# A change to a kernel

A Trainium2 kernel in Tile for eight cores. Each change is traced through the code before it is run; then its result is given, and at the end why.

## The inputs

From the reference program:

~~~python
kernel_name = 'mk_xattn_ffn_d1_seqx_r2_e29240'
~~~

The reference program's inputs, by name, type and shape, before any split over the cores:

~~~text
x: bfloat16 [16, 224, 512]
ctx_1024: bfloat16 [16, 750, 512]
L0_xattn_Wq: bfloat16 [512, 512]
L0_xattn_bq: bfloat16 [512]
L0_xattn_Wk: bfloat16 [512, 512]
L0_xattn_bk: bfloat16 [512]
L0_xattn_Wv: bfloat16 [512, 512]
L0_xattn_bv: bfloat16 [512]
L0_xattn_Wo: bfloat16 [512, 512]
L0_xattn_bo: bfloat16 [512]
L0_ffn_w_gate: bfloat16 [1408, 512]
L0_ffn_w_up: bfloat16 [1408, 512]
L0_ffn_w_down: bfloat16 [512, 1408]
~~~

## The kernel

This version passes the check below.

~~~python
import math
from contextlib import ExitStack
from concourse import bass, mybir
from concourse.masks import make_identity
from concourse.kernels.custom_comms.mesh import tile_mesh_allgather_device
BF = mybir.dt.bfloat16
F32 = mybir.dt.float32
I16 = mybir.dt.int16
I32 = mybir.dt.int32
A = mybir.AluOpType
AF = mybir.ActivationFunctionType
AX = mybir.AxisListType
NB, SQ, SK, D = 2, 224, 750, 512
TP = 112
KP = 125
NKT = 6
I = 1408
IH = 704
GROUPS = [list(range(8))]
SLOT = I + 6 * 128
LOOK = 3
SAFE = 2.0 ** 60
def input_shard_spec():
    all8 = ("core_a", "core_b", "hbm")
    quad = ("core_a", "core_b")
    return {
        "x": (all8, None, None),
        "ctx_1024": (all8, None, None),
        "L0_ffn_w_gate": ("hbm", quad),
        "L0_ffn_w_up": ("hbm", quad),
        "L0_ffn_w_down": (quad, "hbm"),
    }
def bcast(ap, n):
    return ap.unsqueeze(2).broadcast_to([ap.shape[0], ap.shape[1], n])
def kernel(tc, ins, outs):
    nc = tc.nc
    out = outs[0]
    PS = bass.MemoryType.PSUM
    with ExitStack() as stack:
        open_pool = lambda **k: stack.enter_context(tc.tile_pool(**k))
        cp = open_pool(name="const", bufs=1)
        wp = open_pool(name="work", bufs=2)
        psS = open_pool(name="pS", bufs=2, space=PS)
        psA = open_pool(name="pA", bufs=1, space=PS)
        psG = open_pool(name="pG", bufs=3, space=PS)
        early = ExitStack()
        ep = early.enter_context(tc.tile_pool(name="early", bufs=1))
        wnat = {}
        ctx = [ep.tile([KP, NKT, D], BF, name=f"ctx{b}") for b in range(NB)]
        xs = [cp.tile([TP, 2, D], BF, name=f"xin{b}") for b in range(NB)]
        def load_w(name, eng):
            t = ep.tile([128, 4, D], BF, name=f"nat_{name}")
            eng.dma_start(out=t[:], in_=ins[f"L0_xattn_{name}"][:, :].rearrange("(o p) c -> p o c", p=128))
            wnat[name] = t
        cview = [ins["ctx_1024"][b].rearrange("(t p) d -> p t d", p=KP) for b in range(NB)]
        xview = [ins["x"][b].rearrange("(t p) d -> p t d", p=TP) for b in range(NB)]
        for t in range(0, NKT, 2):
            nc.sync.dma_start(out=ctx[0][:, t:t + 2, :], in_=cview[0][:, t:t + 2, :])
        nc.scalar.dma_start(out=xs[0][:], in_=xview[0])
        load_w("Wk", nc.scalar)
        load_w("Wq", nc.sync)
        bias_nat = cp.tile([16, 128], BF, name="bias_nat")
        for i, n in enumerate(("bq", "bk", "bv", "bo")):
            nc.gpsimd.dma_start(
                out=bias_nat[4 * i:4 * i + 4, :], in_=ins[f"L0_xattn_{n}"].rearrange("(o p) -> o p", p=128)
            )
        bo_row = cp.tile([1, D], BF, name="bo_row")
        nc.gpsimd.dma_start(out=bo_row[:], in_=ins["L0_xattn_bo"].rearrange("(o p) -> o p", o=1))
        load_w("Wv", nc.sync)
        W = ep.tile([128, I + IH], BF, name="Wffn")
        wg, wu, wd = ins["L0_ffn_w_gate"], ins["L0_ffn_w_up"], ins["L0_ffn_w_down"]
        Wgu = W[:, 0:I].rearrange("p (t c) -> p t c", c=128)
        nc.sync.dma_start(out=Wgu[:, 0:5, :], in_=wg[0:640, :].rearrange("(t p) c -> p t c", p=128))
        nc.sync.dma_start(out=Wgu[0:64, 5, :], in_=wg[640:704, :])
        nc.sync.dma_start(out=Wgu[64:128, 5, :], in_=wu[0:64, :])
        nc.sync.dma_start(out=Wgu[:, 6:11, :], in_=wu[64:704, :].rearrange("(t p) c -> p t c", p=128))
        nc.sync.dma_start(out=W[:, I:I + IH], in_=wd[:, :])
        nc.sync.dma_start(out=ctx[1][:], in_=cview[1])
        nc.sync.dma_start(out=xs[1][:], in_=xview[1])
        load_w("Wo", nc.sync)
        ident = cp.tile([128, 128], BF, name="ident")
        make_identity(nc, ident[:])
        ones = cp.tile([128, 32], BF, name="ones")
        nc.vector.memset(ones[:], 1.0)
        ones_row = cp.tile([1, 128], BF, name="ones_row")
        nc.vector.memset(ones_row[:], 1.0)
        ones_f = cp.tile([128, 1], F32, name="ones_f")
        nc.vector.memset(ones_f[:], 1.0)
        mhalf = cp.tile([128, 2], F32, name="mhalf")
        nc.vector.memset(mhalf[:], -0.5)
        def evac(o, i, eng):
            if eng == "v":
                nc.vector.tensor_copy(o, i)
            else:
                nc.scalar.copy(o, i)
        WT = {}
        def transpose_w(name, pairs, eng):
            if name not in WT:
                WT[name] = cp.tile([128, 4, D], BF, name=f"T_{name}")
            t = WT[name]
            for o in pairs:
                ps = psG.tile([128, 4, 2, 128], BF, name="g")
                for o2 in range(2):
                    for c in range(4):
                        nc.tensor.transpose(ps[:, c, o2, :], wnat[name][:, o + o2, c * 128:(c + 1) * 128], ident[:])
                evac(t[:, :, o * 128:(o + 2) * 128], ps[:].rearrange("p c o k -> p c (o k)"), eng)
        ctxT = cp.tile([128, 4, NB * SK], BF, name="ctxT")
        def transpose_ctx(b, t, eng):
            ps = psG.tile([128, 4, 2, 128], BF, name="g")
            for t2 in range(2):
                for c in range(4):
                    nc.tensor.transpose(ps[:, c, t2, :KP], ctx[b][:, t + t2, c * 128:(c + 1) * 128], ident[:KP, :KP])
            evac(
                ctxT[:, :, b * SK + t * KP: b * SK + (t + 2) * KP].rearrange("p c (t k) -> p c t k", k=KP),
                ps[:, :, :, :KP], eng,
            )
        def layernorm(src, dst, n):
            st = wp.tile([TP, n, 6], F32, name="ln_st")
            mv = wp.tile([TP, n, 2], F32, name="ln_mv")
            rs = wp.tile([TP, n], F32, name="ln_rs")
            nm = wp.tile([TP, n], F32, name="ln_nm")
            for t in range(n):
                nc.vector.bn_stats(st[:, t, :], src(t))
                nc.vector.bn_aggr(mv[:, t, :], st[:, t, :])
            nc.vector.tensor_scalar(rs[:], mv[:, :, 1], 1e-5, None, A.add)
            nc.gpsimd.tensor_tensor(rs[:], rs[:], mhalf[:TP, :n], A.pow)
            nc.vector.scalar_tensor_tensor(nm[:], mv[:, :, 0], -1.0, rs[:], A.mult, A.mult)
            for t in range(n):
                nc.scalar.activation(dst(t), src(t), AF.Identity, bias=nm[:, t:t + 1], scale=rs[:, t:t + 1])
        QT = cp.tile([128, 4, NB * SQ], BF, name="QT")
        KT = cp.tile([128, 4, NB * SK], BF, name="KT")
        V = cp.tile([KP, NB * NKT, D], BF, name="V")
        biasT = cp.tile([128, 16], F32, name="biasT")
        xnT = {}
        def norm_x(b, eng):
            xn = wp.tile([TP, 2, D], BF, name="xn")
            layernorm(lambda t: xs[b][:, t, :], lambda t: xn[:, t, :], 2)
            ps = psG.tile([128, 4, 2, TP], BF, name="g")
            for t in range(2):
                for c in range(4):
                    nc.tensor.transpose(ps[:, c, t, :], xn[:, t, c * 128:(c + 1) * 128], ident[:TP, :TP])
            xnT[b] = wp.tile([128, 4, 2 * TP], BF, name="xnT")
            evac(xnT[b][:], ps[:].rearrange("p c t k -> p c (t k)"), eng)
        def biased(o, i, bias, eng):
            if eng == "a":
                nc.scalar.activation(o, i, AF.Identity, bias=bias)
            else:
                nc.vector.tensor_scalar(o, i, bias, None, A.add)
        def proj_q(b, os, eng):
            for o in os:
                pq = psG.tile([128, SQ], F32, name="g")
                for c in range(4):
                    nc.tensor.matmul(pq[:], WT["Wq"][:, c, o * 128:(o + 1) * 128], xnT[b][:, c, :], start=(c == 0), stop=(c == 3))
                biased(QT[:, o, b * SQ:(b + 1) * SQ], pq[:], biasT[:, o:o + 1], eng)
        def proj_k(b, o, eng):
            for n in range(2):
                s = b * SK + n * 375
                pk = psG.tile([128, 375], F32, name="g")
                for c in range(4):
                    nc.tensor.matmul(pk[:], WT["Wk"][:, c, o * 128:(o + 1) * 128], ctxT[:, c, s:s + 375], start=(c == 0), stop=(c == 3))
                biased(KT[:, o, s:s + 375], pk[:], biasT[:, 4 + o:5 + o], eng)
        def proj_v(b, t, eng):
            i = b * NKT + t
            pv = psG.tile([KP, D], F32, name="g")
            for c in range(4):
                nc.tensor.matmul(pv[:], ctxT[:, c, i * KP:(i + 1) * KP], WT["Wv"][:, c, :], start=(c == 0), stop=(c == 3))
            evac(V[:, i, :], pv[:], eng)
        nblk = (I + IH) // 16
        every = cp.tile([128, 8, SLOT], BF, name="every")
        w_am = ep.tile([128, nblk], F32, name="w_am")
        w_sc = ep.tile([128, nblk], F32, name="w_sc")
        w_rs = ep.tile([128, nblk], F32, name="w_rs")
        Wfq = ep.tile([128, I + IH], BF, name="W_q")
        Wb = W[:, :].rearrange("p (b k) -> p b k", k=16)
        def quant_weights(j):
            n3 = 44
            sl = slice(j * n3, (j + 1) * n3)
            am, sc, rs = w_am[:, sl], w_sc[:, sl], w_rs[:, sl]
            nc.vector.tensor_reduce(am, Wb[:, sl, :], AX.X, A.max, apply_absolute_value=True)
            nc.vector.tensor_scalar(sc, am, 1.0 / 6.0, 1e-12, A.mult, A.max)
            nc.vector.reciprocal(rs, sc)
            nc.vector.tensor_scalar(rs, rs, 1.0 - 2.0 ** -20, None, A.mult)
            v = ep.tile([128, n3, 16], F32, name="w_v")
            e = ep.tile([128, n3, 16], F32, name="w_e")
            nc.gpsimd.tensor_tensor(v[:], Wb[:, sl, :], bcast(rs, 16), A.mult)
            nc.vector.tensor_scalar(e[:].bitcast(I32), v[:].bitcast(I32), 0x7F800000, None, A.bitwise_and)
            nc.gpsimd.tensor_scalar(e[:], e[:], 1.0, 1.5 * 2.0 ** 22, A.max, A.mult)
            nc.gpsimd.tensor_tensor(v[:], v[:], e[:], A.add)
            nc.gpsimd.tensor_tensor(v[:], v[:], e[:], A.subtract)
            nc.gpsimd.tensor_tensor(
                Wfq[:, j * 704:(j + 1) * 704].rearrange("p (b k) -> p b k", k=16), v[:], bcast(sc, 16), A.mult
            )
        def share_weights():
            send = ep.tile([128, SLOT], BF, name="send")
            nc.gpsimd.memset(send[:, I + 5 * 128:], 0.0)
            for t0 in range(0, 16, 8):
                ps = psG.tile([128, 8, 128], BF, name="g")
                for t in range(8):
                    nc.tensor.transpose(ps[:, t, :], Wfq[:, (t0 + t) * 128:(t0 + t + 1) * 128], ident[:])
                evac(send[:, t0 * 128:(t0 + 8) * 128], ps[:].rearrange("p t k -> p (t k)"), "v")
            ps = psG.tile([64, 128], BF, name="g")
            nc.tensor.transpose(ps[:], Wfq[:, 2048:2112], ident[:])
            evac(send[0:64, 2048:2176], ps[:], "v")
            tile_mesh_allgather_device(tc, every[:], send[:], "R p f -> S p R f", replica_groups=GROUPS)
        OT = cp.tile([128, 4, NB * SQ], BF, name="OT")
        chk = cp.tile([128, 8], F32, name="chk")
        sscale = 1.0 / math.sqrt(32.0)
        units = [(b, o, kp) for b in range(NB) for o in range(4) for kp in range(3)]
        ptiles = {}
        avt = {}
        def emit_s(u):
            b, o, kp = units[u]
            ptiles[u] = []
            for pr in range(2):
                s = psS.tile([128, 2, D], F32, name="s")
                for kk in range(2):
                    kt = b * NKT + 2 * kp + kk
                    for j in range(2):
                        h = 2 * pr + j
                        nc.tensor.matmul(
                            s[:KP, j, kk * SQ:(kk + 1) * SQ],
                            KT[32 * h:32 * h + 32, o, kt * KP:(kt + 1) * KP],
                            QT[32 * h:32 * h + 32, o, b * SQ:(b + 1) * SQ],
                            start=True, stop=True,
                        )
                p = wp.tile([KP, 2, 2, SQ], BF, name="P", bufs=2 * LOOK + 3)
                nc.scalar.activation(
                    p[:].rearrange("p j k q -> p j (k q)"), s[:KP, :, 0:2 * SQ], AF.Exp, scale=sscale
                )
                ptiles[u].append(p)
        def emit_av(u):
            b, o, kp = units[u]
            if kp == 0:
                avt[b, o] = psA.tile([128, 2, SQ], F32, name="av")
            av = avt[b, o]
            P = ptiles.pop(u)
            for kk in range(2):
                kt = 2 * kp + kk
                for which in range(2):
                    for h in range(4):
                        col = (o * 4 + h) * 32
                        lhsT = V[:, b * NKT + kt, col:col + 32] if which == 0 else ones[:KP, :]
                        nc.tensor.matmul(
                            av[32 * h:32 * h + 32, which, :], lhsT, P[h // 2][:, h % 2, kk, :],
                            start=(kt == 0 and which == 0), stop=(kt == NKT - 1), skip_group_check=True,
                        )
            if kp == 2:
                rec = wp.tile([128, SQ], F32, name="rec")
                scr = wp.tile([128, SQ], F32, name="scr", bufs=1)
                nc.vector.reciprocal(rec[:], av[:, 1, :])
                nc.vector.tensor_tensor(OT[:, o, b * SQ:(b + 1) * SQ], av[:, 0, :], rec[:], A.mult)
                nc.vector.tensor_tensor_reduce(
                    scr[:], av[:, 1, :], rec[:], 1.0, 0.0, A.add, A.max, chk[:, 4 * b + o:4 * b + o + 1]
                )
        flag = cp.tile([1, 1], I32, name="flag")
        def emit_flag():
            good = wp.tile([128, 8], F32, name="good", bufs=1)
            gsum = wp.tile([128, 1], F32, name="gsum", bufs=1)
            nc.vector.tensor_scalar(good[:], chk[:], SAFE, None, A.is_lt)
            nc.vector.tensor_reduce(gsum[:], good[:], AX.X, A.add)
            pf = psG.tile([1, 1], F32, name="g")
            nc.tensor.matmul(pf[:], gsum[:], ones_f[:], start=True, stop=True)
            nc.vector.tensor_copy(flag[:], pf[:])
        def safe_attention(sp):
            for b in range(NB):
                with tc.For_i(0, 4, 1) as o:
                    kst = sp.tile([128, SK], BF, name="kst")
                    qst = sp.tile([128, SQ], BF, name="qst")
                    vst = sp.tile([KP, NKT, 128], BF, name="vst")
                    nc.vector.tensor_copy(kst[:], KT[:, bass.ds(o, 1), b * SK:(b + 1) * SK].rearrange("p a c -> p (a c)"))
                    nc.vector.tensor_copy(qst[:], QT[:, bass.ds(o, 1), b * SQ:(b + 1) * SQ].rearrange("p a c -> p (a c)"))
                    nc.vector.tensor_copy(vst[:], V[:, b * NKT:(b + 1) * NKT, bass.ds(o * 128, 128)])
                    po = psA.tile([128, SQ], F32, name="av")
                    for h in range(4):
                        r = slice(32 * h, 32 * h + 32)
                        for t in range(2):
                            s = psS.tile([TP, 2, D], F32, name="s")
                            for n in range(2):
                                nc.tensor.matmul(
                                    s[:, n, 0:375], qst[r, t * TP:(t + 1) * TP], kst[r, n * 375:(n + 1) * 375],
                                    start=True, stop=True,
                                )
                            mx = sp.tile([TP, 1], F32, name="mx")
                            nc.vector.tensor_reduce(mx[:], s[:, :, 0:375], AX.XY, A.max)
                            nc.vector.tensor_scalar(mx[:], mx[:], -sscale, None, A.mult)
                            p = sp.tile([TP, SK], BF, name="p")
                            sm = sp.tile([TP, 1], F32, name="sm")
                            nc.scalar.activation(
                                p[:].rearrange("p (n c) -> p n c", n=2), s[:, :, 0:375], AF.Exp,
                                bias=mx[:], scale=sscale, accum_out=sm[:],
                            )
                            nc.vector.reciprocal(sm[:], sm[:])
                            nc.vector.tensor_scalar(p[:], p[:], sm[:], None, A.mult)
                            pt = psG.tile([KP, NKT, 128], BF, name="g")
                            for k in range(NKT):
                                nc.tensor.transpose(pt[:, k, :TP], p[:, k * KP:(k + 1) * KP], ident[:TP, :TP])
                            pT = sp.tile([KP, NKT, TP], BF, name="pT")
                            nc.vector.tensor_copy(pT[:], pt[:, :, :TP])
                            for k in range(NKT):
                                nc.tensor.matmul(
                                    po[r, t * TP:(t + 1) * TP], vst[:, k, r], pT[:, k, :],
                                    start=(k == 0), stop=(k == NKT - 1), skip_group_check=True,
                                )
                    nc.vector.tensor_copy(OT[:, bass.ds(o, 1), b * SQ:(b + 1) * SQ].rearrange("p a c -> p (a c)"), po[:])
        cvec = cp.tile([TP, D], F32, name="cvec")
        def bias_const():
            pc = psG.tile([TP, D], F32, name="g")
            bvr = wp.tile([128, 4, TP], BF, name="bvr", bufs=1)
            nc.gpsimd.tensor_copy(bvr[:], bcast(biasT[:, 8:12], TP))
            for c in range(4):
                nc.tensor.matmul(pc[:], bvr[:, c, :], WT["Wo"][:, c, :], start=(c == 0), stop=False)
            nc.tensor.matmul(pc[:], ones_row[:, :TP], bo_row[:], start=False, stop=True)
            evac(cvec[:], pc[:], "v")
        def quant(src, dst, nb, q_on_pool=True):
            n = nb * 16
            v3 = lambda t: t.rearrange("p (b k) -> p b k", k=16)
            am = wp.tile([TP, nb], F32, name="q_am", bufs=3)
            sc = wp.tile([TP, nb], F32, name="q_sc", bufs=3)
            rs = wp.tile([TP, nb], F32, name="q_rs", bufs=3)
            v = wp.tile([TP, n], BF, name="q_v", bufs=3)
            e = wp.tile([TP, n], BF, name="q_e", bufs=3)
            nc.vector.tensor_reduce(am[:], v3(src), AX.X, A.max, apply_absolute_value=True)
            nc.vector.tensor_scalar(sc[:], am[:], 1.0 / 6.0, 1e-12, A.mult, A.max)
            nc.vector.reciprocal(rs[:], sc[:])
            nc.gpsimd.tensor_tensor(v3(v[:]), v3(src), bcast(rs[:], 16), A.mult)
            nc.vector.tensor_scalar(e[:].bitcast(I16), v[:].bitcast(I16), 0x7F80, None, A.bitwise_and)
            nc.vector.tensor_scalar(e[:], e[:], 1.0, 96.0, A.max, A.mult)
            nc.vector.tensor_tensor(v[:], v[:], e[:], A.add)
            nc.vector.tensor_tensor(v[:], v[:], e[:], A.subtract)
            eng = nc.gpsimd if q_on_pool else nc.vector
            eng.tensor_tensor(v3(dst), v3(v[:]), bcast(sc[:], 16), A.mult)
        x1 = cp.tile([TP, 4, D], F32, name="x1")
        xqT = cp.tile([128, 4, 4 * TP], BF, name="xqT")
        def wo_ln(b):
            xn2 = wp.tile([TP, 2, D], BF, name="xn")
            xq = wp.tile([TP, 2, D], BF, name="xq")
            for t in range(2):
                g = 2 * b + t
                nc.gpsimd.tensor_tensor(x1[:, g, :], xs[b][:, t, :], cvec[:], A.add)
                po = psG.tile([TP, D], F32, name="g")
                for c in range(4):
                    nc.tensor.matmul(po[:], OT[:, c, g * TP:(g + 1) * TP], WT["Wo"][:, c, :], start=(c == 0), stop=(c == 3))
                nc.vector.tensor_tensor(x1[:, g, :], po[:], x1[:, g, :], A.add)
            layernorm(lambda t: x1[:, 2 * b + t, :], lambda t: xn2[:, t, :], 2)
            for t in range(2):
                quant(xn2[:, t, :], xq[:, t, :], 32)
            ps = psG.tile([128, 4, 2, TP], BF, name="g")
            for t in range(2):
                for c in range(4):
                    nc.tensor.transpose(ps[:, c, t, :], xq[:, t, c * 128:(c + 1) * 128], ident[:TP, :TP])
            evac(xqT[:, :, b * SQ:(b + 1) * SQ], ps[:].rearrange("p c t k -> p c (t k)"), "v")
        def gate_up(g, fp):
            hqT = fp.tile([128, 2, 6, TP], BF, name="hqT", bufs=3)
            for hh in range(2):
                h = fp.tile([TP, IH], BF, name="h")
                hq = fp.tile([TP, IH], BF, name="hq")
                for sub in range(2):
                    pg = psG.tile([TP, 352], F32, name="g")
                    for c in range(4):
                        nc.tensor.matmul(pg[:], xqT[:, c, g * TP:(g + 1) * TP], every[:, 2 * c + hh, sub * 352:(sub + 1) * 352], start=(c == 0), stop=(c == 3))
                    sg = fp.tile([TP, 352], BF, name="sg")
                    nc.scalar.activation(sg[:], pg[:], AF.Silu)
                    pu = psG.tile([TP, 352], F32, name="g")
                    for c in range(4):
                        nc.tensor.matmul(pu[:], xqT[:, c, g * TP:(g + 1) * TP], every[:, 2 * c + hh, IH + sub * 352:IH + (sub + 1) * 352], start=(c == 0), stop=(c == 3))
                    nc.vector.tensor_tensor(h[:, sub * 352:(sub + 1) * 352], pu[:], sg[:], A.mult)
                quant(h[:], hq[:], 44)
                ps = psS.tile([128, 6, TP], BF, name="s")
                for j in range(6):
                    w = 128 if j < 5 else 64
                    nc.tensor.transpose(ps[:w, j, :], hq[:, j * 128:j * 128 + w], ident[:TP, :TP])
                evac(hqT[:, hh, 0:5, :], ps[:, 0:5, :], "a")
                evac(hqT[0:64, hh, 5, :], ps[0:64, 5, :], "a")
            return hqT
        def down(g, hqT, fp):
            pd = psA.tile([TP, D], F32, name="av")
            n = 0
            for hh in range(2):
                for j in range(6):
                    w = 128 if j < 5 else 64
                    rhs = every[:w, :, I + j * 128:I + (j + 1) * 128].rearrange("p (c two) k -> p c two k", two=2)[:, :, hh, :]
                    nc.tensor.matmul(pd[:], hqT[:w, hh, j, :], rhs, start=(n == 0), stop=(n == 11))
                    n += 1
            og = fp.tile([TP, D], BF, name="og", bufs=4)
            nc.vector.tensor_tensor(og[:], pd[:], x1[:, g, :], A.add)
            ga = fp.tile([TP, 8, D], BF, name="ga", bufs=2)
            tile_mesh_allgather_device(tc, ga[:], og[:], "R p f -> S p R f", replica_groups=GROUPS)
            b, t = divmod(g, 2)
            ov = out[:, :, :].rearrange("(r b) (t p) d -> b t p r d", b=2, p=TP)
            nc.sync.dma_start(out=ov[b, t], in_=ga[:])
        pb = psG.tile([128, 16], BF, name="g")
        nc.tensor.transpose(pb[:], bias_nat[:], ident[:16, :16])
        nc.vector.tensor_copy(biasT[:], pb[:])
        transpose_ctx(0, 0, "v")
        transpose_ctx(0, 2, "a")
        norm_x(0, "v")
        transpose_ctx(0, 4, "v")
        transpose_w("Wk", (0,), "a")
        proj_k(0, 0, "v")
        transpose_w("Wq", (0,), "a")
        proj_q(0, (0,), "v")
        emit_s(0)
        emit_s(1)
        emit_s(2)
        transpose_w("Wk", (2,), "v")
        transpose_w("Wq", (2,), "v")
        proj_q(0, (1, 2, 3), "v")
        transpose_w("Wv", (0, 2), "v")
        for t in range(NKT):
            proj_v(0, t, "v")
        proj_k(0, 1, "v")
        fill = {
            1: [lambda: quant_weights(0)],
            2: [lambda: proj_k(0, 2, "v")],
            3: [lambda: transpose_ctx(1, 0, "v"), lambda: quant_weights(1)],
            4: [lambda: transpose_ctx(1, 2, "v"), lambda: proj_k(0, 3, "v")],
            5: [lambda: transpose_ctx(1, 4, "v"), lambda: norm_x(1, "v"), lambda: quant_weights(2)],
            6: [lambda: proj_q(1, range(4), "v")],
            7: [lambda: proj_k(1, 0, "v"), share_weights],
            8: [lambda: proj_v(1, 0, "v"), lambda: proj_v(1, 1, "v")],
            9: [lambda: proj_v(1, 2, "v"), lambda: proj_v(1, 3, "v")],
            10: [lambda: proj_v(1, 4, "v"), lambda: proj_v(1, 5, "v"), lambda: proj_k(1, 1, "v")],
            12: [lambda: transpose_w("Wo", (0, 2), "v")],
            13: [lambda: proj_k(1, 2, "v")],
            14: [bias_const],
            16: [lambda: proj_k(1, 3, "v")],
            18: [lambda: wo_ln(0)],
        }
        for u in range(len(units)):
            if u + LOOK < len(units):
                emit_s(u + LOOK)
            emit_av(u)
            for f in fill.get(u, ()):
                f()
        emit_flag()
        early.close()
        fp = open_pool(name="ffn", bufs=2, reuse_waits="tile")
        ok = nc.values_load(
            flag[0:1, 0:1], min_val=0, max_val=1024,
            skip_runtime_bounds_check_because="the flag is a count of 1024 comparisons and only steers a branch",
        )
        with tc.If(ok < 1024):
            safe_attention(fp)
            wo_ln(0)
        h0 = gate_up(0, fp)
        wo_ln(1)
        h1 = gate_up(1, fp)
        down(0, h0, fp)
        h2 = gate_up(2, fp)
        down(1, h1, fp)
        h3 = gate_up(3, fp)
        down(2, h2, fp)
        down(3, h3, fp)
~~~

## The check

Each version is built for the chip and then run in the instruction-level simulator with its race detector on. The run must end, and the outputs must be finite and agree with the reference within bounds. A version can fail by a data race, a semaphore race, a deadlock, NaN or inf, wrong values, a read of memory that it has not written, or a refusal by the build. The simulator fills memory that was never written with NaN and refuses most reads of bytes that still belong to an earlier tile. Tile gives a tile its slot at its first write; tiles of one tag take their slots in the order in which the code first writes them, while other ready work may be reordered; a deadlock over slots is found when the kernel is built.

## Change 1, to the kernel above

~~~diff
--- before.py
+++ after.py
@@ -48,38 +48,44 @@
         wnat = {}
         ctx = [ep.tile([KP, NKT, D], BF, name=f"ctx{b}") for b in range(NB)]
         xs = [cp.tile([TP, 2, D], BF, name=f"xin{b}") for b in range(NB)]
-        def load_w(name, eng):
-            t = ep.tile([128, 4, D], BF, name=f"nat_{name}")
-            eng.dma_start(out=t[:], in_=ins[f"L0_xattn_{name}"][:, :].rearrange("(o p) c -> p o c", p=128))
-            wnat[name] = t
         cview = [ins["ctx_1024"][b].rearrange("(t p) d -> p t d", p=KP) for b in range(NB)]
         xview = [ins["x"][b].rearrange("(t p) d -> p t d", p=TP) for b in range(NB)]
-        for t in range(0, NKT, 2):
-            nc.sync.dma_start(out=ctx[0][:, t:t + 2, :], in_=cview[0][:, t:t + 2, :])
+        def load_w(name, eng, half):
+            if name not in wnat:
+                wnat[name] = ep.tile([128, 4, D], BF, name=f"nat_{name}")
+            o = slice(2 * half, 2 * half + 2)
+            src = ins[f"L0_xattn_{name}"][:, :].rearrange("(o p) c -> p o c", p=128)
+            eng.dma_start(out=wnat[name][:, o, :], in_=src[:, o, :])
         nc.scalar.dma_start(out=xs[0][:], in_=xview[0])
-        load_w("Wk", nc.scalar)
-        load_w("Wq", nc.sync)
+        nc.sync.dma_start(out=ctx[0][:, 0:2, :], in_=cview[0][:, 0:2, :])
+        nc.sync.dma_start(out=ctx[0][:, 2:4, :], in_=cview[0][:, 2:4, :])
+        load_w("Wk", nc.scalar, 0)
+        nc.sync.dma_start(out=ctx[0][:, 4:6, :], in_=cview[0][:, 4:6, :])
+        load_w("Wq", nc.sync, 0)
+        load_w("Wv", nc.sync, 0)
+        load_w("Wv", nc.sync, 1)
+        W = ep.tile([128, I + IH], BF, name="Wffn")
+        wg, wu, wd = ins["L0_ffn_w_gate"], ins["L0_ffn_w_up"], ins["L0_ffn_w_down"]
+        Wgu = W[:, 0:I].rearrange("p (t c) -> p t c", c=128)
+        nc.sync.dma_start(out=Wgu[:, 0:5, :], in_=wg[0:640, :].rearrange("(t p) c -> p t c", p=128))
+        nc.sync.dma_start(out=Wgu[0:64, 5, :], in_=wg[640:704, :])
+        nc.sync.dma_start(out=Wgu[64:128, 5, :], in_=wu[0:64, :])
+        load_w("Wk", nc.sync, 1)
+        load_w("Wq", nc.sync, 1)
+        nc.sync.dma_start(out=Wgu[:, 6:11, :], in_=wu[64:704, :].rearrange("(t p) c -> p t c", p=128))
+        nc.sync.dma_start(out=W[:, I:I + IH], in_=wd[:, :])
+        nc.sync.dma_start(out=ctx[1][:], in_=cview[1])
+        nc.sync.dma_start(out=xs[1][:], in_=xview[1])
+        load_w("Wo", nc.sync, 0)
+        load_w("Wo", nc.sync, 1)
+        ident = cp.tile([128, 128], BF, name="ident")
+        make_identity(nc, ident[:])
         bias_nat = cp.tile([16, 128], BF, name="bias_nat")
         for i, n in enumerate(("bq", "bk", "bv", "bo")):
             nc.gpsimd.dma_start(
                 out=bias_nat[4 * i:4 * i + 4, :], in_=ins[f"L0_xattn_{n}"].rearrange("(o p) -> o p", p=128)
             )
         bo_row = cp.tile([1, D], BF, name="bo_row")
-        nc.gpsimd.dma_start(out=bo_row[:], in_=ins["L0_xattn_bo"].rearrange("(o p) -> o p", o=1))
-        load_w("Wv", nc.sync)
-        W = ep.tile([128, I + IH], BF, name="Wffn")
-        wg, wu, wd = ins["L0_ffn_w_gate"], ins["L0_ffn_w_up"], ins["L0_ffn_w_down"]
-        Wgu = W[:, 0:I].rearrange("p (t c) -> p t c", c=128)
-        nc.sync.dma_start(out=Wgu[:, 0:5, :], in_=wg[0:640, :].rearrange("(t p) c -> p t c", p=128))
-        nc.sync.dma_start(out=Wgu[0:64, 5, :], in_=wg[640:704, :])
-        nc.sync.dma_start(out=Wgu[64:128, 5, :], in_=wu[0:64, :])
-        nc.sync.dma_start(out=Wgu[:, 6:11, :], in_=wu[64:704, :].rearrange("(t p) c -> p t c", p=128))
-        nc.sync.dma_start(out=W[:, I:I + IH], in_=wd[:, :])
-        nc.sync.dma_start(out=ctx[1][:], in_=cview[1])
-        nc.sync.dma_start(out=xs[1][:], in_=xview[1])
-        load_w("Wo", nc.sync)
-        ident = cp.tile([128, 128], BF, name="ident")
-        make_identity(nc, ident[:])
         ones = cp.tile([128, 32], BF, name="ones")
         nc.vector.memset(ones[:], 1.0)
         ones_row = cp.tile([1, 128], BF, name="ones_row")
@@ -121,9 +127,11 @@
             nm = wp.tile([TP, n], F32, name="ln_nm")
             for t in range(n):
                 nc.vector.bn_stats(st[:, t, :], src(t))
+            for t in range(n):
                 nc.vector.bn_aggr(mv[:, t, :], st[:, t, :])
             nc.vector.tensor_scalar(rs[:], mv[:, :, 1], 1e-5, None, A.add)
             nc.gpsimd.tensor_tensor(rs[:], rs[:], mhalf[:TP, :n], A.pow)
+            yield
             nc.vector.scalar_tensor_tensor(nm[:], mv[:, :, 0], -1.0, rs[:], A.mult, A.mult)
             for t in range(n):
                 nc.scalar.activation(dst(t), src(t), AF.Identity, bias=nm[:, t:t + 1], scale=rs[:, t:t + 1])
@@ -134,7 +142,8 @@
         xnT = {}
         def norm_x(b, eng):
             xn = wp.tile([TP, 2, D], BF, name="xn")
-            layernorm(lambda t: xs[b][:, t, :], lambda t: xn[:, t, :], 2)
+            yield from layernorm(lambda t: xs[b][:, t, :], lambda t: xn[:, t, :], 2)
+            yield
             ps = psG.tile([128, 4, 2, TP], BF, name="g")
             for t in range(2):
                 for c in range(4):
@@ -180,11 +189,11 @@
             nc.vector.tensor_scalar(sc, am, 1.0 / 6.0, 1e-12, A.mult, A.max)
             nc.vector.reciprocal(rs, sc)
             nc.vector.tensor_scalar(rs, rs, 1.0 - 2.0 ** -20, None, A.mult)
-            v = ep.tile([128, n3, 16], F32, name="w_v")
-            e = ep.tile([128, n3, 16], F32, name="w_e")
-            nc.gpsimd.tensor_tensor(v[:], Wb[:, sl, :], bcast(rs, 16), A.mult)
+            v = ep.tile([128, n3, 16], F32, name="w_v", bufs=2)
+            e = ep.tile([128, n3, 16], F32, name="w_e", bufs=2)
+            nc.vector.tensor_tensor(v[:], Wb[:, sl, :], bcast(rs, 16), A.mult)
             nc.vector.tensor_scalar(e[:].bitcast(I32), v[:].bitcast(I32), 0x7F800000, None, A.bitwise_and)
-            nc.gpsimd.tensor_scalar(e[:], e[:], 1.0, 1.5 * 2.0 ** 22, A.max, A.mult)
+            nc.vector.tensor_scalar(e[:], e[:], 1.0, 1.5 * 2.0 ** 22, A.max, A.mult)
             nc.gpsimd.tensor_tensor(v[:], v[:], e[:], A.add)
             nc.gpsimd.tensor_tensor(v[:], v[:], e[:], A.subtract)
             nc.gpsimd.tensor_tensor(
@@ -252,68 +261,76 @@
                 nc.vector.tensor_tensor_reduce(
                     scr[:], av[:, 1, :], rec[:], 1.0, 0.0, A.add, A.max, chk[:, 4 * b + o:4 * b + o + 1]
                 )
-        flag = cp.tile([1, 1], I32, name="flag")
-        def emit_flag():
-            good = wp.tile([128, 8], F32, name="good", bufs=1)
+        flags = [cp.tile([1, 1], I32, name=f"flag{b}") for b in range(NB)]
+        def emit_flag(b):
+            good = wp.tile([128, 4], F32, name="good", bufs=1)
             gsum = wp.tile([128, 1], F32, name="gsum", bufs=1)
-            nc.vector.tensor_scalar(good[:], chk[:], SAFE, None, A.is_lt)
+            nc.vector.tensor_scalar(good[:], chk[:, 4 * b:4 * b + 4], SAFE, None, A.is_lt)
             nc.vector.tensor_reduce(gsum[:], good[:], AX.X, A.add)
             pf = psG.tile([1, 1], F32, name="g")
             nc.tensor.matmul(pf[:], gsum[:], ones_f[:], start=True, stop=True)
-            nc.vector.tensor_copy(flag[:], pf[:])
-        def safe_attention(sp):
-            for b in range(NB):
-                with tc.For_i(0, 4, 1) as o:
-                    kst = sp.tile([128, SK], BF, name="kst")
-                    qst = sp.tile([128, SQ], BF, name="qst")
-                    vst = sp.tile([KP, NKT, 128], BF, name="vst")
-                    nc.vector.tensor_copy(kst[:], KT[:, bass.ds(o, 1), b * SK:(b + 1) * SK].rearrange("p a c -> p (a c)"))
-                    nc.vector.tensor_copy(qst[:], QT[:, bass.ds(o, 1), b * SQ:(b + 1) * SQ].rearrange("p a c -> p (a c)"))
-                    nc.vector.tensor_copy(vst[:], V[:, b * NKT:(b + 1) * NKT, bass.ds(o * 128, 128)])
-                    po = psA.tile([128, SQ], F32, name="av")
-                    for h in range(4):
-                        r = slice(32 * h, 32 * h + 32)
-                        for t in range(2):
-                            s = psS.tile([TP, 2, D], F32, name="s")
-                            for n in range(2):
-                                nc.tensor.matmul(
-                                    s[:, n, 0:375], qst[r, t * TP:(t + 1) * TP], kst[r, n * 375:(n + 1) * 375],
-                                    start=True, stop=True,
-                                )
-                            mx = sp.tile([TP, 1], F32, name="mx")
-                            nc.vector.tensor_reduce(mx[:], s[:, :, 0:375], AX.XY, A.max)
-                            nc.vector.tensor_scalar(mx[:], mx[:], -sscale, None, A.mult)
-                            p = sp.tile([TP, SK], BF, name="p")
-                            sm = sp.tile([TP, 1], F32, name="sm")
-                            nc.scalar.activation(
-                                p[:].rearrange("p (n c) -> p n c", n=2), s[:, :, 0:375], AF.Exp,
-                                bias=mx[:], scale=sscale, accum_out=sm[:],
-                            )
-                            nc.vector.reciprocal(sm[:], sm[:])
-                            nc.vector.tensor_scalar(p[:], p[:], sm[:], None, A.mult)
-                            pt = psG.tile([KP, NKT, 128], BF, name="g")
-                            for k in range(NKT):
-                                nc.tensor.transpose(pt[:, k, :TP], p[:, k * KP:(k + 1) * KP], ident[:TP, :TP])
-                            pT = sp.tile([KP, NKT, TP], BF, name="pT")
-                            nc.vector.tensor_copy(pT[:], pt[:, :, :TP])
-                            for k in range(NKT):
-                                nc.tensor.matmul(
-                                    po[r, t * TP:(t + 1) * TP], vst[:, k, r], pT[:, k, :],
-                                    start=(k == 0), stop=(k == NKT - 1), skip_group_check=True,
-                                )
-                    nc.vector.tensor_copy(OT[:, bass.ds(o, 1), b * SQ:(b + 1) * SQ].rearrange("p a c -> p (a c)"), po[:])
+            nc.vector.tensor_copy(flags[b][:], pf[:])
+        def guard(b, sp):
+            ok = nc.values_load(
+                flags[b][0:1, 0:1], min_val=0, max_val=512,
+                skip_runtime_bounds_check_because="the flag is a count of 512 comparisons and only steers a branch",
+            )
+            with tc.If(ok < 512):
+                safe_attention(b, sp)
+        def safe_attention(b, sp):
+            with tc.For_i(0, 4, 1) as o, tc.For_i(0, 2, 1) as t:
+                kst = sp.tile([128, SK], BF, name="kst", bufs=1)
+                qst = sp.tile([128, TP], BF, name="qst", bufs=1)
+                vst = sp.tile([KP, NKT, 128], BF, name="vst", bufs=1)
+                nc.vector.tensor_copy(kst[:], KT[:, bass.ds(o, 1), b * SK:(b + 1) * SK].rearrange("p a c -> p (a c)"))
+                nc.vector.tensor_copy(
+                    qst[:], QT[:, bass.ds(o, 1), bass.ds(b * SQ + t * TP, TP)].rearrange("p a c -> p (a c)")
+                )
+                nc.vector.tensor_copy(vst[:], V[:, b * NKT:(b + 1) * NKT, bass.ds(o * 128, 128)])
+                po = psA.tile([128, TP], F32, name="av")
+                for h in range(4):
+                    r = slice(32 * h, 32 * h + 32)
+                    s = psS.tile([TP, 2, D], F32, name="s")
+                    for n in range(2):
+                        nc.tensor.matmul(s[:, n, 0:375], qst[r, :], kst[r, n * 375:(n + 1) * 375], start=True, stop=True)
+                    mx = sp.tile([TP, 1], F32, name="mx", bufs=1)
+                    nc.vector.tensor_reduce(mx[:], s[:, :, 0:375], AX.XY, A.max)
+                    nc.vector.tensor_scalar(mx[:], mx[:], -sscale, None, A.mult)
+                    p = sp.tile([TP, SK], BF, name="p", bufs=1)
+                    sm = sp.tile([TP, 1], F32, name="sm", bufs=1)
+                    nc.scalar.activation(
+                        p[:].rearrange("p (n c) -> p n c", n=2), s[:, :, 0:375], AF.Exp,
+                        bias=mx[:], scale=sscale, accum_out=sm[:],
+                    )
+                    nc.vector.reciprocal(sm[:], sm[:])
+                    nc.vector.tensor_scalar(p[:], p[:], sm[:], None, A.mult)
+                    pt = psG.tile([KP, NKT, 128], BF, name="g")
+                    for k in range(NKT):
+                        nc.tensor.transpose(pt[:, k, :TP], p[:, k * KP:(k + 1) * KP], ident[:TP, :TP])
+                    pT = sp.tile([KP, NKT, TP], BF, name="pT", bufs=1)
+                    nc.vector.tensor_copy(pT[:], pt[:, :, :TP])
+                    for k in range(NKT):
+                        nc.tensor.matmul(
+                            po[r, :], vst[:, k, r], pT[:, k, :],
+                            start=(k == 0), stop=(k == NKT - 1), skip_group_check=True,
+                        )
+                nc.vector.tensor_copy(
+                    OT[:, bass.ds(o, 1), bass.ds(b * SQ + t * TP, TP)].rearrange("p a c -> p (a c)"), po[:]
+                )
         cvec = cp.tile([TP, D], F32, name="cvec")
         def bias_const():
             pc = psG.tile([TP, D], F32, name="g")
             bvr = wp.tile([128, 4, TP], BF, name="bvr", bufs=1)
+            nc.gpsimd.dma_start(out=bo_row[:], in_=ins["L0_xattn_bo"].rearrange("(o p) -> o p", o=1))
             nc.gpsimd.tensor_copy(bvr[:], bcast(biasT[:, 8:12], TP))
             for c in range(4):
                 nc.tensor.matmul(pc[:], bvr[:, c, :], WT["Wo"][:, c, :], start=(c == 0), stop=False)
             nc.tensor.matmul(pc[:], ones_row[:, :TP], bo_row[:], start=False, stop=True)
             evac(cvec[:], pc[:], "v")
-        def quant(src, dst, nb, q_on_pool=True):
+        def quant(src, dst, nb, pool=True):
             n = nb * 16
             v3 = lambda t: t.rearrange("p (b k) -> p b k", k=16)
+            eng = nc.gpsimd if pool else nc.vector
             am = wp.tile([TP, nb], F32, name="q_am", bufs=3)
             sc = wp.tile([TP, nb], F32, name="q_sc", bufs=3)
             rs = wp.tile([TP, nb], F32, name="q_rs", bufs=3)
@@ -322,132 +339,184 @@
             nc.vector.tensor_reduce(am[:], v3(src), AX.X, A.max, apply_absolute_value=True)
             nc.vector.tensor_scalar(sc[:], am[:], 1.0 / 6.0, 1e-12, A.mult, A.max)
             nc.vector.reciprocal(rs[:], sc[:])
-            nc.gpsimd.tensor_tensor(v3(v[:]), v3(src), bcast(rs[:], 16), A.mult)
+            eng.tensor_tensor(v3(v[:]), v3(src), bcast(rs[:], 16), A.mult)
+            yield
             nc.vector.tensor_scalar(e[:].bitcast(I16), v[:].bitcast(I16), 0x7F80, None, A.bitwise_and)
             nc.vector.tensor_scalar(e[:], e[:], 1.0, 96.0, A.max, A.mult)
             nc.vector.tensor_tensor(v[:], v[:], e[:], A.add)
             nc.vector.tensor_tensor(v[:], v[:], e[:], A.subtract)
-            eng = nc.gpsimd if q_on_pool else nc.vector
             eng.tensor_tensor(v3(dst), v3(v[:]), bcast(sc[:], 16), A.mult)
+        def both(*gens):
+            live = list(gens)
+            while live:
+                for g in list(live):
+                    if next(g, "end") == "end":
+                        live.remove(g)
+                if live:
+                    yield
         x1 = cp.tile([TP, 4, D], F32, name="x1")
         xqT = cp.tile([128, 4, 4 * TP], BF, name="xqT")
+        def x_bias(b):
+            for t in range(2):
+                nc.gpsimd.tensor_tensor(x1[:, 2 * b + t, :], xs[b][:, t, :], cvec[:], A.add)
         def wo_ln(b):
             xn2 = wp.tile([TP, 2, D], BF, name="xn")
             xq = wp.tile([TP, 2, D], BF, name="xq")
             for t in range(2):
                 g = 2 * b + t
-                nc.gpsimd.tensor_tensor(x1[:, g, :], xs[b][:, t, :], cvec[:], A.add)
                 po = psG.tile([TP, D], F32, name="g")
                 for c in range(4):
                     nc.tensor.matmul(po[:], OT[:, c, g * TP:(g + 1) * TP], WT["Wo"][:, c, :], start=(c == 0), stop=(c == 3))
                 nc.vector.tensor_tensor(x1[:, g, :], po[:], x1[:, g, :], A.add)
-            layernorm(lambda t: x1[:, 2 * b + t, :], lambda t: xn2[:, t, :], 2)
-            for t in range(2):
-                quant(xn2[:, t, :], xq[:, t, :], 32)
+            yield from layernorm(lambda t: x1[:, 2 * b + t, :], lambda t: xn2[:, t, :], 2)
+            yield
+            yield from both(*[quant(xn2[:, t, :], xq[:, t, :], 32) for t in range(2)])
+            yield
             ps = psG.tile([128, 4, 2, TP], BF, name="g")
             for t in range(2):
                 for c in range(4):
                     nc.tensor.transpose(ps[:, c, t, :], xq[:, t, c * 128:(c + 1) * 128], ident[:TP, :TP])
             evac(xqT[:, :, b * SQ:(b + 1) * SQ], ps[:].rearrange("p c t k -> p c (t k)"), "v")
-        def gate_up(g, fp):
-            hqT = fp.tile([128, 2, 6, TP], BF, name="hqT", bufs=3)
-            for hh in range(2):
-                h = fp.tile([TP, IH], BF, name="h")
-                hq = fp.tile([TP, IH], BF, name="hq")
-                for sub in range(2):
-                    pg = psG.tile([TP, 352], F32, name="g")
-                    for c in range(4):
-                        nc.tensor.matmul(pg[:], xqT[:, c, g * TP:(g + 1) * TP], every[:, 2 * c + hh, sub * 352:(sub + 1) * 352], start=(c == 0), stop=(c == 3))
-                    sg = fp.tile([TP, 352], BF, name="sg")
-                    nc.scalar.activation(sg[:], pg[:], AF.Silu)
-                    pu = psG.tile([TP, 352], F32, name="g")
-                    for c in range(4):
-                        nc.tensor.matmul(pu[:], xqT[:, c, g * TP:(g + 1) * TP], every[:, 2 * c + hh, IH + sub * 352:IH + (sub + 1) * 352], start=(c == 0), stop=(c == 3))
-                    nc.vector.tensor_tensor(h[:, sub * 352:(sub + 1) * 352], pu[:], sg[:], A.mult)
-                quant(h[:], hq[:], 44)
-                ps = psS.tile([128, 6, TP], BF, name="s")
-                for j in range(6):
-                    w = 128 if j < 5 else 64
-                    nc.tensor.transpose(ps[:w, j, :], hq[:, j * 128:j * 128 + w], ident[:TP, :TP])
-                evac(hqT[:, hh, 0:5, :], ps[:, 0:5, :], "a")
-                evac(hqT[0:64, hh, 5, :], ps[0:64, 5, :], "a")
-            return hqT
-        def down(g, hqT, fp):
+        hqT = {}
+        def gate_up(g, hh, fp, pool=True):
+            if hh == 0:
+                hqT[g] = fp.tile([128, 2, 6, TP], BF, name="hqT", bufs=3)
+            h = fp.tile([TP, IH], BF, name="h", bufs=3)
+            hq = fp.tile([TP, IH], BF, name="hq", bufs=3)
+            sg = fp.tile([TP, 2, 352], BF, name="sg")
+            acc = []
+            for base in (0, IH):
+                pg = psS.tile([TP, 2, D], F32, name="s")
+                for c in range(4):
+                    for sub in range(2):
+                        nc.tensor.matmul(
+                            pg[:, sub, 0:352], xqT[:, c, g * TP:(g + 1) * TP],
+                            every[:, 2 * c + hh, base + sub * 352:base + (sub + 1) * 352],
+                            start=(c == 0), stop=(c == 3),
+                        )
+                if base == 0:
+                    nc.scalar.activation(sg[:], pg[:, :, 0:352], AF.Silu)
+                else:
+                    nc.vector.tensor_tensor(h[:].rearrange("p (s c) -> p s c", s=2), pg[:, :, 0:352], sg[:], A.mult)
+            yield from quant(h[:], hq[:], 44, pool)
+            yield
+            ps = psG.tile([128, 6, TP], BF, name="g")
+            for j in range(6):
+                w = 128 if j < 5 else 64
+                nc.tensor.transpose(ps[:w, j, :], hq[:, j * 128:j * 128 + w], ident[:TP, :TP])
+            evac(hqT[g][:, hh, 0:5, :], ps[:, 0:5, :], "a")
+            evac(hqT[g][0:64, hh, 5, :], ps[0:64, 5, :], "a")
+        def down(g, fp):
             pd = psA.tile([TP, D], F32, name="av")
             n = 0
             for hh in range(2):
                 for j in range(6):
                     w = 128 if j < 5 else 64
                     rhs = every[:w, :, I + j * 128:I + (j + 1) * 128].rearrange("p (c two) k -> p c two k", two=2)[:, :, hh, :]
-                    nc.tensor.matmul(pd[:], hqT[:w, hh, j, :], rhs, start=(n == 0), stop=(n == 11))
+                    nc.tensor.matmul(pd[:], hqT[g][:w, hh, j, :], rhs, start=(n == 0), stop=(n == 11))
                     n += 1
-            og = fp.tile([TP, D], BF, name="og", bufs=4)
+            og = fp.tile([TP, D], BF, name="og")
             nc.vector.tensor_tensor(og[:], pd[:], x1[:, g, :], A.add)
-            ga = fp.tile([TP, 8, D], BF, name="ga", bufs=2)
+            ga = fp.tile([TP, 8, D], BF, name="ga")
             tile_mesh_allgather_device(tc, ga[:], og[:], "R p f -> S p R f", replica_groups=GROUPS)
             b, t = divmod(g, 2)
             ov = out[:, :, :].rearrange("(r b) (t p) d -> b t p r d", b=2, p=TP)
             nc.sync.dma_start(out=ov[b, t], in_=ga[:])
+        stack.enter_context(tc.manual_schedule())
+        step = lambda g: next(g, None)
+        n0 = norm_x(0, "v")
+        step(n0)
         pb = psG.tile([128, 16], BF, name="g")
         nc.tensor.transpose(pb[:], bias_nat[:], ident[:16, :16])
+        transpose_ctx(0, 0, "v")
+        step(n0)
         nc.vector.tensor_copy(biasT[:], pb[:])
-        transpose_ctx(0, 0, "v")
         transpose_ctx(0, 2, "a")
-        norm_x(0, "v")
+        step(n0)
         transpose_ctx(0, 4, "v")
         transpose_w("Wk", (0,), "a")
+        transpose_w("Wq", (0,), "v")
         proj_k(0, 0, "v")
-        transpose_w("Wq", (0,), "a")
-        proj_q(0, (0,), "v")
+        proj_q(0, (0,), "a")
         emit_s(0)
+        transpose_w("Wv", (0,), "v")
         emit_s(1)
+        transpose_w("Wv", (2,), "v")
+        proj_v(0, 0, "v")
         emit_s(2)
-        transpose_w("Wk", (2,), "v")
-        transpose_w("Wq", (2,), "v")
-        proj_q(0, (1, 2, 3), "v")
-        transpose_w("Wv", (0, 2), "v")
-        for t in range(NKT):
-            proj_v(0, t, "v")
+        proj_v(0, 1, "v")
         proj_k(0, 1, "v")
+        proj_q(0, (1,), "v")
+        n1 = norm_x(1, "v")
+        w0 = wo_ln(0)
         fill = {
-            1: [lambda: quant_weights(0)],
-            2: [lambda: proj_k(0, 2, "v")],
-            3: [lambda: transpose_ctx(1, 0, "v"), lambda: quant_weights(1)],
-            4: [lambda: transpose_ctx(1, 2, "v"), lambda: proj_k(0, 3, "v")],
-            5: [lambda: transpose_ctx(1, 4, "v"), lambda: norm_x(1, "v"), lambda: quant_weights(2)],
-            6: [lambda: proj_q(1, range(4), "v")],
-            7: [lambda: proj_k(1, 0, "v"), share_weights],
+            0: [lambda: proj_v(0, 2, "v"), lambda: proj_v(0, 3, "v")],
+            1: [lambda: proj_v(0, 4, "v"), lambda: proj_v(0, 5, "v"), lambda: quant_weights(0)],
+            2: [lambda: transpose_w("Wk", (2,), "v"), lambda: transpose_w("Wq", (2,), "v"),
+                lambda: proj_k(0, 2, "v"), lambda: proj_q(0, (2,), "v")],
+            3: [lambda: proj_q(0, (3,), "v"), lambda: transpose_ctx(1, 0, "v"), lambda: quant_weights(1)],
+            4: [lambda: proj_k(0, 3, "v"), lambda: transpose_ctx(1, 2, "v"), lambda: step(n1)],
+            5: [lambda: transpose_ctx(1, 4, "v"), lambda: step(n1), lambda: quant_weights(2)],
+            6: [lambda: step(n1), lambda: proj_q(1, range(2), "v")],
+            7: [lambda: proj_q(1, range(2, 4), "v"), lambda: proj_k(1, 0, "v")],
             8: [lambda: proj_v(1, 0, "v"), lambda: proj_v(1, 1, "v")],
-            9: [lambda: proj_v(1, 2, "v"), lambda: proj_v(1, 3, "v")],
-            10: [lambda: proj_v(1, 4, "v"), lambda: proj_v(1, 5, "v"), lambda: proj_k(1, 1, "v")],
-            12: [lambda: transpose_w("Wo", (0, 2), "v")],
-            13: [lambda: proj_k(1, 2, "v")],
-            14: [bias_const],
-            16: [lambda: proj_k(1, 3, "v")],
-            18: [lambda: wo_ln(0)],
+            9: [lambda: proj_v(1, 2, "v"), share_weights],
+            10: [lambda: proj_v(1, 3, "v"), lambda: proj_v(1, 4, "v")],
+            11: [lambda: proj_v(1, 5, "v"), lambda: proj_k(1, 1, "v")],
+            12: [lambda: transpose_w("Wo", (0, 2), "v"), lambda: emit_flag(0)],
+            13: [bias_const, lambda: x_bias(0), lambda: x_bias(1)],
+            14: [lambda: proj_k(1, 2, "v")],
+            15: [lambda: step(w0)],
+            16: [lambda: proj_k(1, 3, "v"), lambda: step(w0)],
+            18: [lambda: step(w0)],
+            19: [lambda: step(w0)],
+            21: [lambda: step(w0)],
         }
+        fp = None
         for u in range(len(units)):
             if u + LOOK < len(units):
                 emit_s(u + LOOK)
             emit_av(u)
             for f in fill.get(u, ()):
                 f()
-        emit_flag()
-        early.close()
-        fp = open_pool(name="ffn", bufs=2, reuse_waits="tile")
-        ok = nc.values_load(
-            flag[0:1, 0:1], min_val=0, max_val=1024,
-            skip_runtime_bounds_check_because="the flag is a count of 1024 comparisons and only steers a branch",
-        )
-        with tc.If(ok < 1024):
-            safe_attention(fp)
-            wo_ln(0)
-        h0 = gate_up(0, fp)
-        wo_ln(1)
-        h1 = gate_up(1, fp)
-        down(0, h0, fp)
-        h2 = gate_up(2, fp)
-        down(1, h1, fp)
-        h3 = gate_up(3, fp)
-        down(2, h2, fp)
-        down(3, h3, fp)
+            if u == 14:
+                early.close()
+                fp = open_pool(name="ffn", bufs=2, reuse_waits="tile")
+                guard(0, fp)
+        gu = {(g, hh): gate_up(g, hh, fp, pool=(g < 3)) for g in range(4) for hh in range(2)}
+        step(gu[0, 0])
+        emit_flag(1)
+        step(gu[0, 1])
+        step(gu[0, 0])
+        guard(1, fp)
+        w1 = wo_ln(1)
+        step(w1)
+        step(gu[0, 1])
+        step(w1)
+        step(gu[1, 0])
+        step(gu[0, 0])
+        step(w1)
+        step(gu[1, 1])
+        step(gu[0, 1])
+        step(w1)
+        step(gu[1, 0])
+        down(0, fp)
+        step(w1)
+        step(gu[1, 1])
+        step(gu[2, 0])
+        step(gu[1, 0])
+        step(gu[2, 1])
+        step(gu[1, 1])
+        step(gu[2, 0])
+        down(1, fp)
+        step(gu[3, 0])
+        step(gu[2, 1])
+        step(gu[2, 0])
+        step(gu[3, 1])
+        step(gu[3, 0])
+        step(gu[2, 1])
+        down(2, fp)
+        step(gu[3, 1])
+        step(gu[3, 0])
+        step(gu[3, 1])
+        down(3, fp)
~~~

### Trace

1. Hunks in order.
- Loads: `load_w` takes a half, and the DMAs are reordered over the sync and scalar queues. `bias_nat` loads after the identity, and `bo_row` loads inside `bias_const`.
- `layernorm` and `norm_x` become generators.
- `quant_weights`: `w_v` and `w_e` get `bufs=2`, and two operations move to VectorE.
- Flag: one per batch, with `guard(b, sp)`. `safe_attention` loops over o and t, with its own tiles at `bufs=1`.
- `quant` becomes a generator that yields after the scale multiply. `both` interleaves generators.
- `x_bias` is split from `wo_ln`. `gate_up` is per (g, hh), with its accumulators in tag `s` and its transposes in tag `g`.
- `down`: `og` at two buffers.
- Tail: `tc.manual_schedule()` is entered and everything is hand-stepped. `early` closes at u = 14.

2. Loads. Are both halves of every weight written before a read? Wk and Wq have half 0 early and half 1 after the first gate and up loads. Wv and Wo have both halves. `transpose_w("Wk", (0,))` reads only o = 0 and 1, which is half 0. `transpose_w("Wk", (2,))` reads half 1. `bo_row` is written in `bias_const` before its matmul. `bias_nat` is written before `pb`. All bytes have a writer.

3. SBUF space, since `early` grows, in bytes per partition with 32-byte padding.
- const: 4096 + 1920 + 16384 + 12000 + 3584 + 12000 + 12288 + 64 + 34816 + 3584 + 32 + 64 + 2048 + 8192 + 3584 = 114656.
- work: 320 (ln) + 4096 + 3584 + 16128 (P) + 1792 + 896 + 64 + 896 + 1728 + 8448 + 4096 = 42048.
- early: 12288 + 16384 + 4224 + 1632 + 4224 + 11264 + 4352 = 54368.
- The total is 211072. The Trainium skill's SBUF page gives about 208 KiB usable after the descriptor scratch, so about 1,700 bytes remain.
- The later `ffn` pool: 6176 + 8064 + 8448 + 2816 + 2048 + 16384 = 43936, smaller than the `early` pool that it replaces. It fits on the printed lines. Any buffer inside the allgather helper is not printed.

4. PSUM. Tag `s` is two banks by 2 buffers, `av` one bank, `g` one bank by 3, which makes eight. The new `[128, 6, TP]` bf16 tile in `g` is 1344 bytes. `pg[:, sub, 0:352]` keeps each accumulation group in its own bank, so interleaving sub inside c clears no other group's bits. In each VectorE multiply in `gate_up` only `pg` is in PSUM, since `sg` is in SBUF. This is legal.

5. Step counts. `norm_x` needs 3 steps; n0 gets 3 and n1 gets 3, at u = 4, 5 and 6. `wo_ln` goes as follows.
- Step 1 runs to the yield in `layernorm`.
- Step 2 finishes it.
- Step 3 is the first round of `both`: each `quant` runs to its yield.
- Step 4 finishes both and stops at the following yield.
- Step 5 transposes.

w0 is stepped at 15, 16, 18, 19 and 21, and w1 five times. Each `gate_up` needs 3 and gets 3. Nothing is left unfinished: `down(0)` follows the third steps of gu[0,0] and gu[0,1], `down(3)` those of gu[3,0] and gu[3,1].

6. Guards. `emit_flag(0)` runs at u = 12 and reads `chk[:, 0:4]`, written at u = 2, 5, 8 and 11. `guard(0)` at u = 14 precedes `step(w0)` at 15. The (1, 0) `av` tile closes at u = 14 with kp = 2, so the one `av` slot is free for `po`. `guard(1)` precedes w1. `early.close()` comes after the last reads: Wo at 12, `send` at 9.

7. Slots in `work` for tags `q_sc` and `q_v`, `bufs=3`. Does the interleaving ever hold four? Within one `quant`, `q_v` and `q_sc` are written before the yield and last read after it, by `eng.tensor_tensor(v3(dst), v3(v[:]), bcast(sc[:], 16), A.mult)`. `wo_ln` and `gate_up` share these tags, because both call the same `quant` with `wp`. By hand over the tail:
- gu[0,0] step 1: 1 live.
- gu[0,1] step 1: 2 live.
- gu[0,0] step 2: 1 live.
- w1 step 1: the Wo projection, the residual add and statistics only.
- gu[0,1] step 2: 0 live.
- w1 step 2: end of layernorm.
- gu[1,0] step 1: 1 live.
- gu[0,0] step 3: transposes only.
- w1 step 3: `both` starts two quants, 3 live.
- gu[1,1] step 1: a fourth `q_sc`, then a fourth `q_v`.

8. Can any of the three be released before that fourth write? The two of w1 end in w1 step 4, which the code places two calls later. That of gu[1,0] ends at `step(gu[1,0])` after that. So every release stands behind the fourth first write in code order. `q_sc` is met first: `nc.vector.tensor_scalar(sc[:], am[:], 1.0 / 6.0, 1e-12, A.mult, A.max)` of gu[1,1] on VectorE.

The releases need `nc.vector.tensor_scalar(e[:].bitcast(I16), ...)` and the add and subtract of the earlier quants, also on VectorE and later in its stream. If VectorE keeps that order, the blocked write holds up the instructions that the releases need.

9. Could the scheduler move w1 step 4 ahead? A reordering scheduler might, since those instructions write only `q_e` and `xq`, whose slots are free. But the change adds `stack.enter_context(tc.manual_schedule())` before all of this, and the hand-placed steps suggest that the code order is meant to be kept. The body of `manual_schedule` is not printed; on its name the order holds, and the cycle is found when slots are assigned at build.

10. Remaining tags. `hq` has at most two live at once, with three buffers. `h` is read only in its own first step. `hqT` has three buffers; hqT[3]'s first write comes after `down(1)`. `xn` and `xq` have two. `g`: `pb` is released by the `biasT` copy before the fourth `g` tile. `q_e` has three slots: w1 step 4 uses two and they end there. In the later tail, gu[2,0], gu[1,1] and gu[2,1] never hold more than two `q_v` at once.

11. Weighing. Loads, guards, PSUM and counts close; the space sum is tight but fits. The one fault is four concurrently live `q_sc` and `q_v` tiles over three slots at gu[1,1] step 1, with all releases needing instructions later in VectorE's code order. The forecast is a slot deadlock found at build, with the residual doubt on whether manual scheduling keeps strict order.

Verdict before the run: it deadlocks (chance of passing: 10 in 100).

### Result

The version deadlocked.

~~~text
concourse.bass_interp.DeadlockException: Deadlock detected!
Tile q_sc_1998 (needed by I-2003, InstTensorScalarPtr from kernel.py::340) is waiting for a slot of tag 'q_sc' (without tag= or offset=, a tile's tag is its name) of pool 'work' (bufs=3); all of that tag's slots are held by q_sc_1939, q_sc_1957, q_sc_1966.
If the tiles on a line above must be live at the same time, raise bufs= for their tag or give some of them another tag.
Core 0, ins I-2004, InstReciprocal from kernel.py::341 deadlocked waiting for instruction I-2003, InstTensorScalarPtr from kernel.py::340 to complete in instruction I-2004
Core 0, ins I-2005, InstTensorTensor from kernel.py::342 deadlocked waiting for instruction I-2004, InstReciprocal from kernel.py::341 to complete in instruction I-2005
Core 0, ins I-2015, InstTensorScalarPtr from kernel.py::344 deadlocked waiting for instruction I-2004, InstReciprocal from kernel.py::341 to start in instruction I-2015
Core 0, ins I-2016, InstTensorScalarPtr from kernel.py::345 deadlocked waiting for instruction I-2015, InstTensorScalarPtr from kernel.py::344 to complete in instruction I-2016
Core 0, ins I-2017, InstTensorTensor from kernel.py::346 deadlocked waiting for instruction I-2016, InstTensorScalarPtr from kernel.py::345 to complete in instruction I-2017
Core 0, ins I-2017, InstTensorTensor from kernel.py::346 deadlocked waiting for instruction I-2015, InstTensorScalarPtr from kernel.py::344 to complete in instruction I-2017
Core 0, ins I-2018, InstTensorTensor from kernel.py::347 deadlocked waiting for instruction I-2016, InstTensorScalarPtr from kernel.py::345 to complete in instruction I-2018
Core 0, ins I-2018, InstTensorTensor from kernel.py::347 deadlocked waiting for instruction I-2017, InstTensorTensor from kernel.py::346 to complete in instruction I-2018
Core 0, ins I-2019, InstTensorTensor from kernel.py::348 deadlocked waiting for instruction I-2018, InstTensorTensor from kernel.py::347 to complete in instruction I-2019
[cut]
~~~

## Trying a fix

Steps 7 and 8 found it: `q_sc_1998` is the fourth tile, of gu[1,1]; `q_sc_1939`, `q_sc_1957` and `q_sc_1966` are gu[1,0]'s and w1's two. Starting gu[1,1] after w1's fourth step frees two slots first and, unlike a fourth buffer, takes no SBUF.

~~~diff
--- before.py
+++ after.py
@@ -497,7 +497,7 @@
         step(gu[0, 0])
         step(w1)
-        step(gu[1, 1])
         step(gu[0, 1])
         step(w1)
+        step(gu[1, 1])
         step(gu[1, 0])
         down(0, fp)
~~~

At w1's third step three `q_sc` and `q_v` tiles are live; its fourth step leaves one, gu[1,1] makes two, and the later tail never passes two. Step counts, the five `work` tags of `quant` and the SBUF total are unchanged. What remains is a fault that the deadlock hid: the two `og` buffers beside the unprinted allgather helper, or a race around the two guards. These are likely closed by the tile waits. Chance of passing: 79 in 100.

The patched version passed the check.

The run confirms that with gu[1,1] begun after w1's fourth step the slots suffice, and that no fault was hidden behind the deadlock in the check; the patched version was not run on a chip. The patch cures the fault. It gives up placing gu[1,1]'s matmuls and scale multiply ahead of w1's fourth step. A fourth buffer for `q_sc` and `q_v` was another place: 1600 bytes of the about 1,700 left.

## Why change 1 failed

A tile of a full tag gets a slot only when an earlier one has had its last use. The message supplies the slot count. The code order supplies the cycle, because `manual_schedule()` keeps each engine's instructions as written, so the VectorE instructions that the releases need, placed behind the blocked write, cannot be moved ahead of it.

The original kernel ran each `quant` to its end in one call, with no manual schedule, so the code left none suspended while another began.

On a chip. The build stops while the instructions are being ordered, so no program exists and nothing reaches a chip.

The trace in hindsight. Steps 7 and 8 decided it, and they hold: the message names the tag, the count of three and the instruction that they reach by hand.

The space sums recount to 211072 and 43936.

Step 9 says that the instructions of w1's fourth step write only `q_e` and `xq`. Their add and subtract also write `v`, but that tile already has its slot, so the point stands. Step 9 rested on the unprinted body of `manual_schedule`. The result settles that doubt: I-2015, likely the `bitwise_and` of w1's fourth step, waits for I-2004 to start, so the code order held. Step 3 left the allgather helper's buffers open; the patched version keeps every helper call and buffer count and passed, so they fit.

To carry over. When a helper with temporaries becomes a generator stepped by hand under a manual schedule, count for each tag the instances suspended between first write and last read at every step. Compare the peak with `bufs`, including callers that start several at once. A peak above `bufs` deadlocks when the releases depend on instructions that stand behind the waiting write in its engine's order.
